# A change to a kernel

A Trainium2 kernel in raw Bass. Each change is traced through the code before it is run; then its result is given, and at the end why.

## The inputs

The reference program's inputs, by name, type and shape:

~~~text
L0_attn_a_x: float32 [4, 1024, 512]
L0_attn_a_Wqkv: float32 [512, 1536]
L0_attn_a_bqkv: float32 [1536]
L0_attn_a_Wo: float32 [512, 512]
L0_attn_a_bo: float32 [512]
L0_attn_b_W_in: float32 [5152, 512]
L0_attn_b_conv_w: float32 [4608, 1, 4]
L0_attn_b_conv_b: float32 [4608]
L0_attn_b_z_bias: float32 [512]
L0_attn_b_D: float32 [32]
L0_attn_b_W_out: float32 [512, 512]
L0_ffn_Wr: float32 [512, 8]
L0_ffn_br: float32 [8]
L0_ffn_Wd: float32 [8, 512, 16]
L0_ffn_bd: float32 [8, 16]
L0_ffn_Wu: float32 [8, 16, 512]
L0_ffn_bu: float32 [8, 512]
~~~

## The kernel

This version passes the check below. Parts that the changes do not touch are left out, as marked.

~~~python
from contextlib import ExitStack
import concourse.bass as bass
from concourse import mybir
F32 = mybir.dt.float32
F32R = mybir.dt.float32r
BF16 = mybir.dt.bfloat16
ALU = mybir.AluOpType
ACT = mybir.ActivationFunctionType
AX = mybir.AxisListType
P = 128
NB = 4
L = 1024
D = 512
TT = L // P
HALF = TT // 2
KT = D // P
HB = 512
HEADS, HS = 16, 32
GROUPS = HEADS * HS // P
SCALE = float(HS) ** -0.5
ORDER = [(0, 0), (0, 3), (0, 2), (0, 1), (1, 0), (1, 7), (1, 6), (1, 5), (1, 4), (1, 1), (1, 2), (1, 3)]
UNITS = len(ORDER)
SCORE_BANK = [2, 4, 2] + [4] * 7 + [2, 4]
BANK_FREE = [-1, 0, 1, 2, 4, 5, 6, 7, 8, 9, 3, 10]
AHEAD = {2: (0, 1, 2, 3), 3: (4, 5), 4: (6, 7), 5: (8, 9, 10, 11), 6: (12, 13), 7: (14, 15)}
TURN_AT = 9
PROJECT_AT = (4, 6, 8, 10)
MAX_BANK = [0, 1, 2, 3, 0, 2, 0, 2]
MAX_FREE = [-1, -1, 0, 0, 2, 4, 5, 6]
def span(u):
    c, s = ORDER[u]
    t0 = max(c * HB, s * P)
    return c, s, t0, (c + 1) * HB - t0
NEG = -1.0e30
STACK = 3 * HS
E, R = 8, 16
ER = E * R
ZC = ER + E
BONUS = 3.0 * (1.0 - 1 / 1250)
NH, NS, HD = 32, 64, 16
PAIRS = NH // 2
CONV_TILES = (D + 2 * NH * NS) // P
Z_TILE = CONV_TILES
A_ROW = (CONV_TILES + KT) * P
TAPS = 4
XZ_BANK = [0, 2, 4, 2, 0, 2, 4, 2]
NC = L // P
EPS = 1e-5
WIN = 256
class Signal:
    def __init__(self, sem, per):
        self.sem, self.per = sem, per
    def wait(self, eng, n, k):
        eng.wait_ge(self.sem, n * self.per + (k + 1))
class Chain:
    def __init__(self, eng, sem, per, n):
        self.eng, self.sem, self.per, self.n, self.k = eng, sem, per, n, 0
    def done(self, ins):
        self.k += 1
        ins.then_inc(self.sem, 1)
    def wait(self):
        self.eng.wait_ge(self.sem, self.n * self.per + self.k)
    def link(self, ins):
        self.done(ins)
        self.wait()
    def end(self):
        assert self.k == self.per, (self.sem, self.k, self.per)
def bc(ap, axis, n):
    a = ap.unsqueeze(axis)
    s = list(a.shape)
    s[axis] = n
    return a.broadcast_to(s)
def hybrid_layer(nc, x, Wqkv, bqkv, Wo, bo, W_in, conv_w, conv_b, z_bias, Dskip, W_out,
                 Wr, br, Wd, bd, Wu, bu, out):
    with ExitStack() as ctx:
        def sb(name, shape, dt=F32, at=ctx):
            return at.enter_context(nc.sbuf_tensor(name, shape, dt))
        def sem(name):
            return ctx.enter_context(nc.semaphore(name))
        def signal(name, per):
            return Signal(sem(name), per)
        in_dram = nc.dram_tensor("in_t", (CONV_TILES + KT, P, KT * P), F32, kind="Internal").ap()
        wout_dram = nc.dram_tensor("wout_t", (P, KT * D), F32, kind="Internal").ap()
        X = sb("X", [P, TT, D])
        uh = sb("uh", [P, KT, L], F32R)
        ul = sb("ul", [P, KT, L], F32R)
        with ExitStack() as c2:
            wo = sb("wo", [P, KT, D], at=c2)
        woh = sb("woh", [P, KT, D], F32R)
        with ExitStack() as c2:
            win_raw = sb("win_raw", [P, 2, 2, 2, KT, P], at=c2)
        win = sb("win", [P, 2, 2, 2, KT, P], F32R)
        wout_raw = win_raw[:, 0].rearrange("p w s k n -> p (w s k n)").rearrange("p (k d) -> p k d", k=KT)
        wol = win[:, 0].rearrange("p w s k n -> p (w s k n)").rearrange("p (k d) -> p k d", k=KT)
        ident = sb("ident", [P, P])
        identb = sb("identb", [P, P], BF16)
        mask_ts = sb("mask_ts", [P, P], BF16)
        mask_st = sb("mask_st", [P, P], BF16)
        tri = sb("tri", [P, P])
        after = sb("after", [P, P], F32R)
        onesr = sb("onesr", [P, P], F32R)
        ones = sb("ones", [P, P])
        before = sb("before", [P, E, E])
        halfs = sb("halfs", [P, TT])
        headof = sb("headof", [P, 2])
        bqk = sb("bqk", [P, 2 * GROUPS])
        bvb = sb("bvb", [P, D])
        bob = sb("bob", [P, D])
        bz = sb("bz", [P, ZC])
        conv = sb("conv", [P, CONV_TILES, TAPS + 1])
        zb = sb("zb", [P, KT])
        nzb = sb("nzb", [P, KT])
        dsk = sb("dsk", [P, KT])
# ... lines 114 to 122 left out
        ps = ctx.enter_context(nc.psum_tensor("ps", [P, 8, HB], F32))
# ... lines 124 to 145 left out
        wv_lo = signal("wv_lo", 1)
# ... lines 147 to 151 left out
        ln_rstd = signal("ln_rstd", 2)
# ... lines 153 to 160 left out
        s_qkw = sem("s_qkw")
        qkw_hi = signal("qkw_hi", 1)
        qkw_lo = signal("qkw_lo", 1)
        pj = signal("pj", 4)
        pj_hi = signal("pj_hi", 4)
        pj_lo = signal("pj_lo", 4)
        vg_done = signal("vg_done", 1)
        s_stack = [[sem(f"s_stack{i}_{hh}") for hh in range(2)] for i in range(2)]
        s_mrow = [sem(f"s_mrow{i}") for i in range(2)]
        a_pe = signal("a_pe", 16)
        a_max = signal("a_max", 16)
        m_pe = signal("m_pe", 1)
        m_act = signal("m_act", 1)
        st_pe = signal("st_pe", 12)
        ex = signal("ex", 12)
        pv = signal("pv", 12)
        o_copied = signal("o_copied", 2)
        o_rec = signal("o_rec", 2)
        o_scaled = signal("o_scaled", 2)
        z_pe = signal("z_pe", TT)
        z_dve = signal("z_dve", TT)
        g_in = signal("g_in", 2)
        g_exp = signal("g_exp", 2)
        g_w = signal("g_w", 2)
        t_pe = signal("t_pe", TT)
        t_act = signal("t_act", TT)
        u_pe = signal("u_pe", TT)
        u_add = signal("u_add", TT)
        al_pe = signal("al_pe", TT)
        al_dve = signal("al_dve", TT)
        sp_act = signal("sp_act", 3)
# ... lines 192 to 195 left out
        xzw_lo = signal("xzw_lo", 2 * KT)
# ... lines 197 to 205 left out
        cp_pool = signal("cp_pool", 1)
# ... lines 207 to 209 left out
        ar_pool = signal("ar_pool", 1)
        cd_act = signal("cd_act", 1)
        xp_pool = signal("xp_pool", 1)
        seg_pool = signal("seg_pool", 4)
        sel_pool = signal("sel_pool", 4)
        st_pool = signal("st_pool", 1)
# ... lines 216 to 232 left out
        s_ysave = sem("s_ysave")
        s_ma = sem("s_ma")
        s_xzc = sem("s_xzc")
        s_bcc = [sem(f"s_bcc{w}") for w in range(2)]
        s_gate = sem("s_gate")
        s_kone = sem("s_kone")
        s_bias = sem("s_bias")
        s_ze = sem("s_ze")
        s_zero = sem("s_zero")
        gate = signal("gate", KT)
        SIGNALS_OF = {
            "vector": [wout_lo, bcw_lo, ln_var, ln_xh, ln_lo, v_done, w_add, pj_lo, a_max, o_copied, o_rec, z_dve, g_in, g_w, u_add,
                       al_dve, a_dve, xz_dve, bc_dve, scan, m_dve, y_mid, y_dve, gate],
            "scalar": [wout_hi, wv_hi, qkw_hi, xzw_hi, bcw_hi, ln_hi, pj_hi, m_act, ex, g_exp, t_act, sp_act, dc_act, xz_act, xt_act, bc_act,
                       bt_act, ed_act, ds_act, dt_act, seg_act, cd_act],
            "gpsimd": [wv_lo, qkw_lo, xzw_lo, ln_rstd, vg_done, o_scaled, cp_pool, ar_pool, xp_pool, seg_pool, sel_pool, st_pool],
            "tensor": [ln_tp, v_pe, w_pe, pj, a_pe, m_pe, st_pe, pv, z_pe, t_pe, u_pe, al_pe, dc_pe,
                       xz_pe, xt_pe, bc_pe, bt_pe, ed_pe, ds_pe, dt_pe, seg_pe, g_pe, yb_pe, ya_pe],
        }
        def start(eng, name):
            for s in SIGNALS_OF[name]:
                eng.sem_inc(s.sem, 1)
        def barrier(eng, b):
            eng.sem_inc(s_tick, 1)
            eng.drain().then_inc(s_bar, 1)
            eng.wait_ge(s_bar, b * 5 + 10)
            eng.sem_inc(s_tick, 1)
        def first_barrier(eng):
            eng.drain().then_inc(s_bar, 1)
            eng.wait_ge(s_bar, 5)
            eng.sem_inc(s_tick, 1)
# ... lines 264 to 271 left out
        with ExitStack() as c:
            V = sb("V", [P, TT, D], at=c)
            VG = sb("VG", [P, TT, P], at=c)
            OT = sb("OT", [P, GROUPS, L], at=c)
# ... lines 276 to 279 left out
            QS = [sb(f"QS{i}", [STACK + 1, 2, L], F32R, at=c) for i in range(2)]
            KS = [sb(f"KS{i}", [STACK + 1, 2, L], F32R, at=c) for i in range(2)]
            EV = [[sb(f"EV{w}{i}", [P, L], F32R, at=c) for i in range(2)] for w in range(2)]
            PR = sb("PR", [P, 2, 2, HB], at=c)
            mneg = sb("mneg", [P, 2, TT], at=c)
            mrow = sb("mrow", [2 * TT, P], F32R, at=c)
            OS = sb("OS", [P, HB], at=c)
# ... lines 287 to 305 left out
        with ExitStack() as c:
# ... lines 307 to 314 left out
            CD = sb("CD", [P, NC, 2, P], at=c)
# ... lines 316 to 318 left out
            BT = sb("BT", [P, NC, P], at=c)
            LM = sb("LM", [P, 4, HB], at=c)
# ... lines 321 to 323 left out
            XP = sb("XP", [P, NC, 2, 2, HD], at=c)
# ... lines 325 to 331 left out
            SB_ = sb("SB", [P, NC, 2, HD], at=c)
# ... lines 333 to 342 left out
        LOADS = 50
        def stack(eng, hf, which=(0, 1)):
            for hh in range(2):
                j = 2 * hf + hh
                for w in which:
                    for r, part in enumerate(((0, 1, 0), (0, 0, 1))[w]):
                        eng.dma_start((QS, KS)[w][hf][r * HS:(r + 1) * HS, hh, :].bitcast(F32),
                                      EV[w][part][j * HS:(j + 1) * HS, :].bitcast(F32)).then_inc(s_stack[hf][hh], 16)
        @block.sync
        def _(sp):
            def load(dst, src, s=s_load):
                sp.dma_start(dst, src, allow_slow_non_contiguous=True).then_inc(s, 16)
            sp.sem_inc(s_ysave, 64)
            def load_rows(n, par):
                sp.dma_start(rows[:, par, :, :], W_in[bass.ds(n * D, D), :].rearrange("(r p) d -> p r d", p=P)
                             ).then_inc(s_pre_in[par], 16)
# ... lines 359 to 384 left out
            def group_weights(g):
                for w in range(2):
                    sp.dma_start(win_raw[:, 0, w, 1],
                                 Wqkv[:, bass.ds(g * P + w * D, P)].rearrange("(k p) n -> p k n", p=P)).then_inc(s_qkw, 16)
            def first_weights():
                sp.dma_start(wv_raw[:, 1], Wqkv[:, 2 * D:3 * D].rearrange("(k p) n -> p k n", p=P)).then_inc(s_wv, 16)
                group_weights(0)
# ... lines 392 to 402 left out
            with sp.Fori(0, NB) as b:
# ... lines 404 to 409 left out
                def maxima(g, hf):
                    m_act.wait(sp, b * 8 + g * 2 + hf, 1)
                    sp.dma_start(QS[hf][STACK:STACK + 1, :, :].bitcast(F32), mrow[:, :].bitcast(F32)).then_inc(s_mrow[hf], 16)
                pj_lo.wait(sp, b * 4, 2)
                stack(sp, 0, (0,))
# ... lines 415 to 430 left out
                def xz_weights(t):
                    r = (0 if t % 2 else Z_TILE) + t // 2
                    sp.dma_start(win_raw[:, t % 2, 0, 1].rearrange("p k n -> p (k n)"), in_dram[r]).then_inc(s_xz[t % 2], 16)
                def pair_weights(j, par, w):
                    sp.dma_start(win_raw[:, par, w, 1].rearrange("p k n -> p (k n)"),
                                 in_dram[bass.ds(j + (KT + w * PAIRS), 1)].rearrange("a p f -> p (a f)")).then_inc(s_bc[par], 16)
# ... lines 437 to 448 left out
                def save_y(j, q):
                    if q == 0:
                        gate.wait(sp, b, m_)
                        sp.sem_inc(s_tick, 1)
                    y_dve.wait(sp, b * PAIRS + j, 1)
                    for c4 in range(4):
                        sp.dma_start(yt[q * 32:(q + 1) * 32, :].rearrange("p (a c l) -> p a c l", a=2, c=4)[:, :, c4, :],
                                     y1[c4 * 32:(c4 + 1) * 32, :, :]).then_inc(s_ysave, 16)
# ... lines 457 to 484 left out
        def _(pe):
# ... lines 486 to 511 left out
            def three(dst, hi_l, lo_l, hi_r, lo_r, first, last):
                pe.matmul(dst, hi_l, hi_r, start=first, stop=False)
                pe.matmul(dst, hi_l, lo_r, start=False, stop=False)
                return pe.matmul(dst, lo_l, hi_r, start=False, stop=last)
            def turn(n, t):
                ln_xh.wait(pe, n, t + 1)
                if t >= 2:
                    ln_lo.wait(pe, n, t - 1)
                for k in range(KT):
                    i = pe.transpose(ps[:, t % 2, k * P:(k + 1) * P], xh[:, t % 2, k * P:(k + 1) * P], ident[:, :])
                i.then_inc(ln_tp.sem, 1)
            def by_tile(n, product):
                for t in range(TT + 1):
                    if t < TT:
                        turn(n, t)
                    if t >= 1:
                        ln_lo.wait(pe, n, t)
                        product(t - 1, slice((t - 1) * P, t * P))
            def experts(n, f):
                def logits(t, tok):
                    if t >= 2:
                        z_dve.wait(pe, f, t - 1)
                    for k in range(KT):
                        i = three(ps[:, 2 + t % 2, 0:WIN], uh[:, k, tok], ul[:, k, tok],
                                  wdr[:, k, 0:WIN], wdr[:, k, ZC:ZC + WIN], k == 0, k == KT - 1)
                    i.then_inc(z_pe.sem, 1)
                by_tile(n, logits)
                for t in range(TT + 1):
                    if t < TT:
# ... lines 541 to 544 left out
                        pe.transpose(ps[:, t % 2, 0:P], hg[:, t, :], ident[:, :])
                        pe.transpose(ps[0:3 * E, t % 2, P:2 * P], w3[:, t, :].bitcast(F32), ident[:, :]).then_inc(t_pe.sem, 1)
                    if t >= 1:
                        q = t - 1
# ... lines 549 to 551 left out
                        pe.matmul(ps[:, 4 + q % 4, :], hgT[:, q % 2, :], wu[:, :], start=True, stop=False)
                        pe.matmul(ps[:, 4 + q % 4, :], w3T[:, q % 2, :], bu3[:, :], start=False, stop=True).then_inc(u_pe.sem, 1)
            def row_product(product, n, ready_before, ready):
                def part(t, k):
                    return product(ps[:, t % 4, :], k, t * P, k == 0, k == KT - 1)
# ... lines 557 to 569 left out
            with pe.Fori(0, NB) as b:
                def values(t, tok):
                    if t == 0:
                        wv_lo.wait(pe, b, 1)
                    if t >= 2:
                        v_done.wait(pe, b, t - 1)
                    for k in range(KT):
                        i = three(ps[:, 2 + t % 2, :], uh[:, k, tok], ul[:, k, tok], wv[:, 0, k, :], wv[:, 1, k, :],
                                  k == 0, k == KT - 1)
                    i.then_inc(v_pe.sem, 1)
                by_tile(b * 4, values)
                def project(g, ch, first=False):
                    w, c = ch // 2, ch % 2
                    if ch == 0:
                        qkw_lo.wait(pe, b * 4 + g, 1)
                    elif not first:
                        pj_lo.wait(pe, b * 4 + g, ch)
                    cols = slice(c * HB, (c + 1) * HB)
                    for k in range(KT):
                        i = three(ps[:, 4 + ch if first else 7, :], win[:, 0, w, 0, k, :], win[:, 0, w, 1, k, :],
                                  uh[:, k, cols], ul[:, k, cols], k == 0, k == KT - 1)
                    i.then_inc(pj.sem, 1)
                def scores_a(p, slot, occ, t16):
                    hh, t = t16 // TT, t16 % TT
                    if t == 0:
                        pe.wait_ge(s_stack[slot][hh], occ * 96 + 96)
                    free = MAX_FREE[t] + hh * TT
                    if free > 0:
# ... lines 598 to 601 left out
                        m = min(HB, n - c)
                        diag = c + m == n
                        i = pe.matmul(ps[:, b0 + c // HB, 0:m], QS[slot][0:STACK, hh, t * P:(t + 1) * P],
                                      KS[slot][0:STACK, hh, c:c + m], start=True, stop=not diag)
                        if diag:
                            i = pe.matmul(ps[:, b0 + c // HB, m - P:m], identb[:, :], mask_ts[:, :], start=False, stop=True)
                    i.then_inc(a_pe.sem, 1)
                def turn_maxima(p):
                    a_max.wait(pe, p, 16)
                    pe.transpose(ps[0:2 * TT, 0, 0:P], mneg[:, :, :].rearrange("p h t -> p (h t)"), ident[:, :]).then_inc(m_pe.sem, 1)
                def scores_b(p, slot, occ, u):
                    c, s, t0, n = span(u)
                    if u == 0:
                        pe.wait_ge(s_mrow[slot], occ * 16 + 16)
                    ex.wait(pe, p, BANK_FREE[u])
                    diag = s * P >= c * HB
                    for hh in range(2):
                        i = pe.matmul(ps[:, SCORE_BANK[u] + hh, 0:n], KS[slot][:, hh, s * P:(s + 1) * P],
                                      QS[slot][:, hh, t0:t0 + n], start=True, stop=not diag)
                        if diag:
                            i = pe.matmul(ps[:, SCORE_BANK[u] + hh, 0:P], identb[:, :], mask_st[:, :], start=False, stop=True)
                    i.then_inc(st_pe.sem, 1)
                def weigh(p, hf, u):
                    c, s, t0, n = span(u)
                    at = t0 - c * HB
                    ex.wait(pe, p, u + 1)
                    if s == 0:
                        o_copied.wait(pe, p, c)
                    last = u == UNITS - 1 or ORDER[u + 1][0] != c
                    for hh in range(2):
                        h = (2 * hf + hh) * HS
                        o, r = hf * 64 + hh * HS, (1 - hf) * 64 + hh * HS
                        pe.matmul(ps[o:o + HS, 6, at:at + n], VG[:, s, h:h + HS],
                                  PR[:, u % 2, hh, 0:n], start=(s == 0), stop=last)
                        i = pe.matmul(ps[r:r + HS, 6, at:at + n], ones[:, 0:HS],
                                      PR[:, u % 2, hh, 0:n], start=(s == 0), stop=last)
                    i.then_inc(pv.sem, 1)
                for ch in range(4):
                    project(0, ch, True)
                for t16 in range(16):
                    scores_a(b * 8, 0, b * 4, t16)
                turn_maxima(b * 8)
                pe.wait_ge(s_kone, b * 2 + 2)
                scores_b(b * 8, 0, b * 4, 0)
                for last in (False, True):
                    with (pe.Fori(0, GROUPS - 1) if not last else ExitStack()) as i_:
                        g = GROUPS - 1 if last else i_
                        for hf in range(2):
# ... lines 650 to 652 left out
                            for u in range(UNITS):
# ... lines 654 to 659 left out
                                if u == 0:
                                    vg_done.wait(pe, p, 1)
                                weigh(p, hf, u)
                                if ahead:
                                    for t16 in AHEAD.get(u, ()):
                                        if t16 == 2:
                                            ex.wait(pe, p, 3)
                                        scores_a(p + 1, 1 - hf, occ + hf, t16)
                                if hf == 0 and not last and u in PROJECT_AT:
                                    project(g + 1, PROJECT_AT.index(u))
                pe.wait_ge(s_wo, b * 16 + 16)
                row_product(lambda dst, k, t0, first, end:
                            pe.matmul(dst, OT[:, k, t0:t0 + P], wo[:, k, :], start=first, stop=end),
                            b * 2, lambda: o_scaled.wait(pe, b * 8 + 5, 2), lambda: o_scaled.wait(pe, b * 8 + 7, 2))
                experts(b * 4 + 1, b * 2)
                def decay_logits(t, tok):
                    if t >= 2:
                        al_dve.wait(pe, b, t - 1)
                    for k in range(KT):
                        i = three(ps[:, 2 + t % 2, 0:WIN], uh[:, k, tok], ul[:, k, tok],
                                  waw[:, k, 0:WIN], waw[:, k, NH:NH + WIN], k == 0, k == KT - 1)
                    i.then_inc(al_pe.sem, 1)
                by_tile(b * 4 + 2, decay_logits)
                def decays():
                    a_dve.wait(pe, b, 1)
                    for at, lhs in ((0, after), (WIN, onesr)):
                        for part, src in enumerate((ah, al)):
                            i = pe.matmul(ps[:, 6, at:at + NC * NH], lhs[:, :], src[:, :, :].rearrange("p c h -> p (c h)"),
                                          start=(part == 0), stop=(part == 1))
                    i.then_inc(dc_pe.sem, 1)
                def turn_x(t):
                    xz_dve.wait(pe, b, 2 * t + 2)
                    if t >= 1:
                        xt_act.wait(pe, b, t)
                    else:
                        dc_act.wait(pe, b, 1)
                    for c in range(NC):
                        i = pe.transpose(ps[:, 6 + c // 4, (c % 4) * P:(c % 4 + 1) * P],
                                         xT[:, t, c * P:(c + 1) * P], ident[:, :])
                    i.then_inc(xt_pe.sem, 1)
                for t in range(2 * KT):
                    xzw_lo.wait(pe, b, t + 1)
                    if t == 1:
                        al_dve.wait(pe, b, TT)
# ... lines 704 to 712 left out
                    elif t >= 2 and t % 2 == 0:
                        turn_x(t // 2 - 1)
                def project_half(n, occ, par, w, c, first=False):
                    if w == 0 and c == 0:
                        bcw_lo.wait(pe, n, 1)
                    if c == 0 and not first:
                        bc_dve.wait(pe, n - 1, w + 1)
                    for k in range(KT):
                        i = three(ps[:, 2 * w + c, :], win[:, par, w, 0, k, :], win[:, par, w, 1, k, :],
                                  uh[:, k, c * HB:(c + 1) * HB], ul[:, k, c * HB:(c + 1) * HB],
                                  k == 0, k == KT - 1)
                    if c:
                        i.then_inc(bc_pe.sem, 1)
                def quarter(c):
                    return slice((c % 4) * 32, (c % 4 + 1) * 32), slice((c // 4) * P, (c // 4 + 1) * P)
                def mix(n, par, ahead):
                    def project_ahead(w, c):
                        if ahead is not None:
                            project_half(n + 1, ahead, 1 - par, w, c)
                    def segment(q):
                        seg_pool.wait(pe, n, q + 1)
                        if q == 1:
                            ed_act.wait(pe, n, 1)
                        if q >= 2:
                            seg_act.wait(pe, n, q - 1)
                        for part, src in enumerate((segh, segl)):
                            i = pe.matmul(ps[:, 4 + 3 * (q % 2), :], after[:, :],
                                          src[:, q % 2, :], start=(part == 0), stop=(part == 1))
                        i.then_inc(seg_pe.sem, 1)
                    def inner(q):
                        if q == 0:
                            cd_act.wait(pe, n, 1)
                        if q == 1:
                            dt_act.wait(pe, n, 1)
                        if q >= 2:
                            m_dve.wait(pe, n, q - 1)
                        for c in (2 * q, 2 * q + 1):
                            i = pe.matmul(ps[:, 5 + q % 2, (c % 2) * WIN:(c % 2 + 1) * WIN], Bt[:, par, c * P:(c + 1) * P],
                                          CD[:, c, :, :].rearrange("p h t -> p (h t)"), start=True, stop=True)
                        i.then_inc(g_pe.sem, 1)
# ... lines 753 to 755 left out
                    for c in range(NC):
                        i = pe.transpose(ps[:, 4 + c // 4, (c % 4) * P:(c % 4 + 1) * P], Bt[:, par, c * P:(c + 1) * P], ident[:, :])
                        if c % 4 == 3:
                            i.then_inc(bt_pe.sem, 1)
                    ar_pool.wait(pe, n, 1)
                    for c in range(NC):
                        rows_, cols = quarter(c)
# ... lines 763 to 784 left out
                    seg_act.wait(pe, n, 3)
                    st_pool.wait(pe, n, 1)
                    for c in range(NC):
                        rows_, cols = quarter(c)
# ... lines 789 to 791 left out
                    m_dve.wait(pe, n, 4)
                    xp_pool.wait(pe, n, 1)
                    for c in range(NC):
                        rows_, cols = quarter(c)
# ... lines 796 to 818 left out
        def _(act):
# ... lines 820 to 837 left out
            def turn(n):
                for t in range(TT):
                    ln_tp.wait(act, n, t + 1)
                    act.copy(uh[:, :, t * P:(t + 1) * P],
                             ps[:, t % 2, :].rearrange("p (k n) -> p k n", k=KT)).then_inc(ln_hi.sem, 1)
            def experts(n, f):
                def exponentials(h):
                    hs = slice(h * HALF, (h + 1) * HALF)
                    g_in.wait(act, f, h + 1)
                    act.activation(gex[:, hs, :], ge_[:, hs, :], ACT.Exp).then_inc(g_exp.sem, 1)
# ... lines 848 to 857 left out
            def group_hi(n):
                act.wait_ge(s_qkw, n * 32 + 32)
                act.copy(win[:, 0, :, 0], win_raw[:, 0, :, 1]).then_inc(qkw_hi.sem, 1)
            def wout_split():
                act.wait_ge(s_wout, b * 16 + 16)
                act.copy(woh[:, :, :], wout_raw).then_inc(wout_hi.sem, 1)
            def pair_hi(n, par, occ):
                act.wait_ge(s_bc[par], occ * 32 + 32)
                act.copy(win[:, par, :, 0], win_raw[:, par, :, 1]).then_inc(bcw_hi.sem, 1)
            with act.Fori(0, NB) as b:
# ... lines 868 to 872 left out
                def project_hi(g, ch, first):
                    w, c = ch // 2, ch % 2
                    if ch == 0 and not first:
                        for i in range(2):
                            for hh in range(2):
                                act.wait_ge(s_stack[i][hh], (b * 4 + g) * 96)
                    pj.wait(act, b * 4 + g, ch + 1)
                    act.sem_inc(s_tick, 1)
                    act.activation(EV[w][0][:, c * HB:(c + 1) * HB], ps[:, 4 + ch if first else 7, :], ACT.Identity,
                                   bias=bqk[:, w * GROUPS:w * GROUPS + 1] if first else
                                   bqk[:, bass.ds(g + w * GROUPS, 1)]).then_inc(pj_hi.sem, 1)
                def maxima(p, prev_slot, prev_occ):
                    m_pe.wait(act, p, 1)
                    if prev_slot is not None:
                        act.wait_ge(s_mrow[prev_slot], prev_occ * 16 + 16)
                    act.copy(mrow[:, :], ps[0:2 * TT, 0, 0:P]).then_inc(m_act.sem, 1)
# ... lines 889 to 893 left out
                for last in (False, True):
                    with (act.Fori(0, GROUPS - 1) if not last else ExitStack()) as i_:
                        g = GROUPS - 1 if last else i_
                        for hf in range(2):
                            p = b * 8 + g * 2 + hf
                            for u in range(UNITS):
                                n = span(u)[3]
                                st_pe.wait(act, p, u + 1)
                                act.activation(PR[:, u % 2, :, 0:n], ps[:, SCORE_BANK[u]:SCORE_BANK[u] + 2, 0:n], ACT.Exp, scale=SCALE).then_inc(ex.sem, 1)
                                if u == TURN_AT and not (last and hf):
                                    maxima(p + 1, hf, b * 4 + g)
# ... lines 905 to 909 left out
                def xz_hi(t):
                    act.wait_ge(s_xz[t % 2], (b * 4 + (t // 2 + 1)) * 16)
                    act.copy(win[:, t % 2, 0, 0], win_raw[:, t % 2, 0, 1]).then_inc(xzw_hi.sem, 1)
# ... lines 913 to 917 left out
                sp_act.wait(act, b, 1)
                act.activation(a_abs[:, :, :], a_abs[:, :, :], ACT.Exp, scale=-1.0).then_inc(sp_act.sem, 1)
                sp_act.wait(act, b, 2)
                act.activation(a_abs[:, :, :], a_abs[:, :, :], ACT.Ln, bias=1.0).then_inc(sp_act.sem, 1)
                def wide(bank):
                    return ps[:, bank:bank + 2, :].rearrange("p a c -> p (a c)")
                def tokens_of_x(m):
                    xt_pe.wait(act, b, m + 1)
                    act.copy(Xtok[:, :, m * P:(m + 1) * P],
                             wide(6).rearrange("p (c n) -> p c n", c=NC)).then_inc(xt_act.sem, 1)
# ... lines 928 to 949 left out
                def tap(n, par, w):
                    if w == 0:
                        cp_pool.wait(act, n, 1)
                    bc_pe.wait(act, n, w + 1)
                    act.activation((Bt, Ct)[w][:, par, :], wide(2 * w), ACT.Identity, scale=cpt[:, par, w, TAPS - 1:TAPS],
                                   bias=cpt[:, par, w, TAPS:TAPS + 1]).then_inc(bc_act.sem, 1)
# ... lines 956 to 970 left out
                    def segment(q):
                        seg_pe.wait(act, n, q + 1)
                        act.activation(LM[:, q, :], ps[:, 4 + 3 * (q % 2), :], ACT.Exp).then_inc(seg_act.sem, 1)
# ... lines 974 to 1002 left out
        def _(dve):
# ... lines 1004 to 1036 left out
            def lo(n, t):
                ln_hi.wait(dve, n, t + 1)
                tok = slice(t * P, (t + 1) * P)
                dve.tensor_tensor(ul[:, :, tok], ps[:, t % 2, :].rearrange("p (k n) -> p k n", k=KT),
                                  uh[:, :, tok].bitcast(F32), ALU.subtract).then_inc(ln_lo.sem, 1)
            def center(n, t):
                if t % HALF == 0:
                    ln_rstd.wait(dve, n, t // HALF + 1)
                if t >= 2:
                    ln_tp.wait(dve, n, t - 1)
                dve.tensor_scalar(xh[:, t % 2, :], X[:, t, :], mv[:, t, 0:1], rstd[:, t:t + 1],
                                  ALU.subtract, ALU.mult).then_inc(ln_xh.sem, 1)
            def first_tiles(n):
                for t in range(2):
                    center(n, t)
            def by_tile(n, take, last_added=None):
                for t in range(TT):
                    if 1 <= t < TT - 1:
                        center(n, t + 1)
                    lo(n, t)
                    if t == 0 and last_added is not None:
                        last_added()
                        tile_stats(n, TT - 1)
                    if t >= 1:
                        take(t - 1)
            def add_tiles(n, product, added, bank, stats_of):
                for t in range(TT):
                    product.wait(dve, n, t + 1)
                    dve.tensor_tensor(X[:, t, :], ps[:, bank + t % 4, :], X[:, t, :], ALU.add).then_inc(added.sem, 1)
                    if stats_of is not None and t >= 1:
                        added.wait(dve, n, t)
                        tile_stats(stats_of, t - 1)
                        if t == HALF + 1:
                            first_tiles(stats_of)
            def experts(n, f, stats_of, last_added):
                ch = Chain(dve, s_gates, 26, f)
                def logits(t):
                    z_pe.wait(dve, f, t + 1)
                    dve.tensor_tensor(zf[:, t, :], ps[:, 2 + t % 2, 0:ZC], bz[:, :], ALU.add).then_inc(z_dve.sem, 1)
# ... lines 1076 to 1108 left out
            def wide(bank):
                return ps[:, bank:bank + 2, :].rearrange("p a c -> p (a c)")
            def pair_lo(n, par):
                bcw_hi.wait(dve, n, 1)
                dve.tensor_tensor(win[:, par, :, 1], win_raw[:, par, :, 1], win[:, par, :, 0].bitcast(F32),
                                  ALU.subtract).then_inc(bcw_lo.sem, 1)
            with dve.Fori(0, NB) as b:
                for par in range(2):
                    dve.wait_ge(s_pre_out[par], 5 * 16)
                def loaded_stats(t):
                    dve.wait_ge(s_x[t], b * 16 + 16)
                    tile_stats(b * 4, t)
                for t in range(HALF + 1):
                    loaded_stats(t)
                def value(t):
                    if t < 2:
                        loaded_stats(t + 6)
                    v_pe.wait(dve, b, t + 1)
                    dve.tensor_tensor(V[:, t, :], ps[:, 2 + t % 2, :], bvb[:, :], ALU.add).then_inc(v_done.sem, 1)
# ... lines 1128 to 1131 left out
                def project_lo(g, ch, first):
                    w, c = ch // 2, ch % 2
                    cols = slice(c * HB, (c + 1) * HB)
                    pj_hi.wait(dve, b * 4 + g, ch + 1)
                    dve.scalar_tensor_tensor(EV[w][1][:, cols], ps[:, 4 + ch if first else 7, :],
                                             bqk[:, w * GROUPS:w * GROUPS + 1] if first else bqk[:, bass.ds(g + w * GROUPS, 1)],
                                             EV[w][0][:, cols].bitcast(F32), ALU.add, ALU.subtract).then_inc(pj_lo.sem, 1)
                def maximum(p, t16):
                    hh, t = t16 // TT, t16 % TT
                    a_pe.wait(dve, p, t16 + 1)
                    b0 = MAX_BANK[t]
                    dve.tensor_reduce(mneg[:, hh, t:t + 1], wide(b0)[:, 0:(t + 1) * P], AX.X, ALU.max, negate=True).then_inc(a_max.sem, 1)
                def take(p, c):
                    pv.wait(dve, p, 4 if c == 0 else 12)
                    o_scaled.wait(dve, p, c)
                    dve.tensor_copy(OS[:, :], ps[:, 6, :]).then_inc(o_copied.sem, 1)
                def invert(p, hf, c, q, parts):
                    if q == 0:
                        o_copied.wait(dve, p, c + 1)
                    cols = slice(q * HB // parts, (q + 1) * HB // parts)
                    i = dve.reciprocal(rec[hf * 64:(hf + 1) * 64, cols], OS[(1 - hf) * 64:(2 - hf) * 64, cols])
                    if q == parts - 1:
                        i.then_inc(o_rec.sem, 1)
# ... lines 1155 to 1178 left out
                def decay_logit(t):
                    al_pe.wait(dve, b, t + 1)
                    dve.tensor_copy(a_raw[:, t, :], ps[:, 2 + t % 2, 0:NH]).then_inc(al_dve.sem, 1)
# ... lines 1182 to 1191 left out
                def taps(dst, src, par_of, ticks, sig):
                    for k in range(1, TAPS):
                        i = dve.scalar_tensor_tensor(dst[:, k:L], src[:, 0:L - k], par_of(TAPS - 1 - k),
                                                     dst[:, k:L], ALU.mult, ALU.add)
                        if k < TAPS - 1:
                            ticks.link(i)
                    i.then_inc(sig.sem, 1)
# ... lines 1199 to 1209 left out
                def conv_pair(n, par, w):
                    ch = Chain(dve, s_bcc[w], 2, n)
                    bc_act.wait(dve, n, w + 1)
                    taps((Bt, Ct)[w][:, par, :], wide(2 * w), lambda k: cpt[:, par, w, k:k + 1], ch, bc_dve)
                    ch.end()
                def mix(n, par, ahead, later):
                    def masked(q):
                        g_pe.wait(dve, n, q + 1)
                        sel_pool.wait(dve, n, q + 1)
                        dve.tensor_tensor(LM[:, q, :], ps[:, 5 + q % 2, :], LM[:, q, :], ALU.mult).then_inc(m_dve.sem, 1)
                    if ahead:
                        conv_pair(n + 1, 1 - par, 0)
                    masked(0)
                    dt_act.wait(dve, n, 1)
                    xp_pool.wait(dve, n, 1)
                    dve.tensor_tensor_scan(Sc[:, :, :].rearrange("p q c -> p (q c)"), E0[:, :, :, :].rearrange("p h q c -> p (h q c)"),
                                           dT[:, :, :].rearrange("p q c -> p (q c)"), 0.0, ALU.mult, ALU.add).then_inc(scan.sem, 1)
# ... lines 1227 to 1247 left out
                    def tile(a):
                        return a[:, one, :].rearrange("p a t -> p (a t)")
# ... lines 1250 to 1260 left out
                    with (dve.Fori(0, KT - 1) if not last else ExitStack()) as i_:
                        m = KT - 1 if last else i_
                        for q in range(4):
                            n = b * PAIRS + m * 4 + q
                            mix(n, q % 2, not (last and q == 3), not (last and q >= 2))
                            if last and q == 2:
                                wout_hi.wait(dve, b, 1)
                                dve.tensor_tensor(wol, wout_raw, woh[:, :, :].bitcast(F32), ALU.subtract).then_inc(wout_lo.sem, 1)
                        gate_tile(m, b * PAIRS + m * 4 + 3)
                add_tiles(b * 2 + 1, w_pe, w_add, 0, b * 4 + 3)
                experts(b * 4 + 3, b * 2 + 1, None, lambda: w_add.wait(dve, b * 2 + 1, TT))
                barrier(dve, b)
        @block.gpsimd
        def _(pool):
            start(pool, "gpsimd")
            fills = [(ident, 0.0), (identb, 0.0), (mask_ts, 0.0), (mask_st, 0.0), (tri, 1.0), (ones, 1.0),
                     (afterf, 1.0), (onesr, 1.0), (before, 1.0), (headof, 1.0), (halfs, -0.5)]
            for dst, value in fills:
                a = dst[tuple(slice(None) for _ in dst.shape)]
                if dst is onesr:
                    a = a.bitcast(F32)
                pool.memset(a, value).then_inc(s_mask, 1)
            pool.memset(wdr[:, :, 2 * ZC:].bitcast(F32), 0.0)
            pool.memset(waw[:, :, 2 * NH:].bitcast(F32), 0.0)
            pool.wait_ge(s_mask, len(fills))
            def select(dst, pattern, cm, base, op, fill):
                return pool.affine_select(out=dst, in_=dst, compare_op=op, fill=fill, base=base,
                                          pattern=pattern, channel_multiplier=cm)
            select(ident[:, :], [[-1, P]], 1, 0, ALU.not_equal, 1.0).then_inc(s_const, 1)
            select(identb[:, :], [[-1, P]], 1, 0, ALU.not_equal, 1.0)
            select(mask_ts[:, :], [[-1, P]], 1, 0, ALU.is_ge, NEG)
            select(mask_st[:, :], [[1, P]], -1, 0, ALU.is_ge, NEG)
            select(tri[:, :], [[1, P]], -1, 0, ALU.is_ge, 0.0)
            select(afterf[:, :], [[-1, P]], 1, 0, ALU.is_gt, 0.0).then_inc(s_mask, 1)
            pool.wait_ge(s_mask, len(fills) + 1)
            pool.tensor_copy(after[:, :], afterf[:, :])
            select(headof[:, 0:1], [[0, 1]], -1, NS - 1, ALU.is_ge, 0.0)
            select(headof[:, 1:2], [[0, 1]], 1, -NS, ALU.is_ge, 0.0)
            select(before[:, :, :], [[1, E], [-1, E]], 0, 0, ALU.is_gt, 0.0).then_inc(s_const, 1)
            with pool.Fori(0, 5) as i:
                for par in range(2):
                    n = i * 2 + par
                    pool.wait_ge(s_pre_ca, n * 2 + 5)
                    pool.wait_ge(s_pre_cd, n * 2 + 5)
                    pool.dma_start(in_dram[bass.ds(n * KT, KT)].rearrange("t p f -> p t f"),
                                   tiles[:, par]).then_inc(s_pre_out[par], 16)
            first_barrier(pool)
            def until(sig, n, k):
                sig.wait(pool, n, k)
                pool.sem_inc(s_tick, 1)
            def inverse_roots(n):
                for h in range(2):
                    until(ln_var, n, h + 1)
                    hs = slice(h * HALF, (h + 1) * HALF)
                    pool.tensor_tensor(rstd[:, hs], veps[:, hs], halfs[:, hs], ALU.pow).then_inc(ln_rstd.sem, 1)
            def lo_in_place(hi, lo, raw):
                return pool.tensor_tensor(lo, raw, hi.bitcast(F32), ALU.subtract)
            def group_lo(n):
                until(qkw_hi, n, 1)
                lo_in_place(win[:, 0, :, 0], win[:, 0, :, 1], win_raw[:, 0, :, 1]).then_inc(qkw_lo.sem, 1)
            with pool.Fori(0, NB) as b:
                for k in range(KT):
                    until(wv_hi, b, k + 1)
                    i = lo_in_place(wv[:, 0, k, :], wv[:, 1, k, :], wv_raw[:, 1, k, :])
                i.then_inc(wv_lo.sem, 1)
                inverse_roots(b * 4)
                until(ln_rstd, b * 4, 2)
# ... lines 1328 to 1332 left out
                def values(g, hf):
                    at = g * P + hf * 64
                    pool.tensor_copy(VG[:, :, hf * 64:(hf + 1) * 64],
                                     V[:, :, at:at + 64] if isinstance(g, int) else V[:, :, bass.ds(at, 64)]
                                     ).then_inc(vg_done.sem, 1)
                until(v_done, b, TT)
                for hf in range(2):
                    values(0, hf)
                for t in range(TT):
                    i = pool.tensor_tensor(X[:, t, :], X[:, t, :], bob[:, :], ALU.add)
                i.then_inc(s_bias, 1)
                pool.wait_ge(s_bias, b + 1)
                pool.sem_inc(s_tick, 1)
                for last in (False, True):
                    with (pool.Fori(0, GROUPS - 1) if not last else ExitStack()) as i_:
                        g = GROUPS - 1 if last else i_
                        for hf in range(2):
                            p = b * 8 + g * 2 + hf
                            if hf == 0 and not last:
                                group_lo(b * 4 + g + 1)
                                until(qkw_lo, b * 4 + g + 1, 1)
                            for c in range(2):
                                until(o_rec, p, c + 1)
                                dst = OT[hf * 64:(hf + 1) * 64, g, c * HB:(c + 1) * HB] if last else \
                                    OT[hf * 64:(hf + 1) * 64, bass.ds(g, 1), c * HB:(c + 1) * HB].rearrange("p a t -> p (a t)")
                                pool.tensor_tensor(dst, OS[hf * 64:(hf + 1) * 64, :], rec[hf * 64:(hf + 1) * 64, :], ALU.mult).then_inc(o_scaled.sem, 1)
                                until(o_scaled, p, c + 1)
                            if not last:
                                values(g + 1, hf)
                                until(vg_done, p + 2, 1)
                inverse_roots(b * 4 + 1)
                inverse_roots(b * 4 + 2)
                for t in range(2 * KT):
                    until(xzw_hi, b, t + 1)
                    lo_in_place(win[:, t % 2, 0, 0], win[:, t % 2, 0, 1], win_raw[:, t % 2, 0, 1]).then_inc(xzw_lo.sem, 1)
                until(bcw_hi, b * PAIRS, 1)
                lo_in_place(win[:, 0, :, 0], win[:, 0, :, 1], win_raw[:, 0, :, 1]).then_inc(bcw_lo.sem, 1)
                pool.memset(XP[:, :, :, :, :], 0.0)
                pool.memset(SB_[:, :, :, :], 0.0)
                until(dc_act, b, 1)
                pool.memset(etot[:, 0, :], 0.0).then_inc(s_zero, 1)
                pool.wait_ge(s_zero, b + 1)
                pool.sem_inc(s_tick, 1)
                def taps_of(n, j, par):
                    pool.tensor_copy(cpt[:, par, 0, :], conv[:, bass.ds(j + KT, 1), :].rearrange("p a k -> p (a k)"))
                    pool.tensor_copy(cpt[:, par, 1, :], conv[:, bass.ds(j + KT + PAIRS, 1), :].rearrange("p a k -> p (a k)")
                                     ).then_inc(cp_pool.sem, 1)
                def mix(n, j, par):
                    two = bass.ds(j * 2, 2)
                    until(yb_pe, n, 0)
                    pool.tensor_copy(arep[:, :, :, :], bc(a_f[:, :, two], 3, HD))
                    pool.tensor_tensor(xd[:, :, :, :], Xtok[:, :, bass.ds(j * 2 * HD, 2 * HD)].rearrange("p c (h q) -> p c h q", h=2),
                                       bc(dec[:, :, two], 3, HD), ALU.mult).then_inc(ar_pool.sem, 1)
                    def segment(q):
                        if q >= 2:
                            until(seg_pe, n, q - 1)
                        for k, (dst, src) in enumerate(((segh, ah), (segl, al))):
                            i = pool.tensor_tensor(dst[:, q % 2, :].rearrange("p (c h t) -> p c h t", c=2, h=2),
                                                   bc(src[:, 2 * q:2 * q + 2, two].bitcast(F32), 3, P),
                                                   bc(bc(tri[:, :], 1, 2), 1, 2), ALU.mult)
                        i.then_inc(seg_pool.sem, 1)
                    def keep(q):
                        until(seg_act, n, q + 1)
                        v = LM[:, q, :].rearrange("p (c t) -> p c t", t=P)
                        pool.affine_select(out=v, in_=v, compare_op=ALU.is_ge, fill=0.0, base=0,
                                           pattern=[[0, 4], [1, P]], channel_multiplier=-1).then_inc(sel_pool.sem, 1)
                    segment(0)
                    segment(1)
                    until(ya_pe, n, 0)
                    for h in range(2):
                        pool.tensor_copy(XP[:, :, h, h, :], Xtok[:, :, bass.ds(j * 2 * HD + h * HD, HD)])
                    pool.tensor_copy(E0[:, :, :, :], bc(etot[:, :, two].rearrange("p c h -> p h c"), 2, HD)).then_inc(xp_pool.sem, 1)
                    segment(2)
                    keep(0)
# ... lines 1407 to 1409 left out
                    for h in range(2):
                        i = pool.tensor_scalar(SB_[:, 1:NC, h, :], Sc[:, h * HD:(h + 1) * HD, 0:NC - 1].rearrange("p q c -> p c q"),
                                               headof[:, h:h + 1], None, ALU.mult)
                    i.then_inc(st_pool.sem, 1)
                    keep(2)
                    keep(3)
# ... lines 1416 to 1430 left out
_INS = ["L0_attn_a_x", "L0_attn_a_Wqkv", "L0_attn_a_bqkv", "L0_attn_a_Wo", "L0_attn_a_bo", "L0_attn_b_W_in",
        "L0_attn_b_conv_w", "L0_attn_b_conv_b", "L0_attn_b_z_bias", "L0_attn_b_D", "L0_attn_b_W_out",
        "L0_ffn_Wr", "L0_ffn_br", "L0_ffn_Wd", "L0_ffn_bd", "L0_ffn_Wu", "L0_ffn_bu"]
def kernel(**inputs):
# ... lines 1435 to 1440 left out
    for name in _INS:
        a = _np.ascontiguousarray(inputs[name])
        arrays[f"in_{name}_dram"] = a
        args.append(nc.dram_tensor(f"in_{name}_dram", a.shape, _mybir.dt.from_np(a.dtype), kind="ExternalInput").ap())
    out = nc.dram_tensor("out_dram", (NB, L, D), _mybir.dt.float32, kind="ExternalOutput").ap()
# ... lines 1446 to 1449 left out
~~~

## The check

Each version is built for the chip and then run in the instruction-level simulator with its race detector on. The run must end, and the outputs must be finite and agree with the reference within bounds. A version can fail by a data race, a semaphore race, a deadlock, NaN or inf, wrong values, a read of memory that it has not written, or a refusal by the build. The simulator fills memory that was never written with NaN and refuses most reads of bytes that still belong to an earlier tile.

## Change 1, to the kernel above

~~~diff
--- before.py
+++ after.py
@@ -31,6 +31,7 @@
     c, s = ORDER[u]
     t0 = max(c * HB, s * P)
     return c, s, t0, (c + 1) * HB - t0
+DIAGONAL = [u for u in range(UNITS) if ORDER[u][1] * P >= ORDER[u][0] * HB]
 NEG = -1.0e30
 STACK = 3 * HS
 E, R = 8, 16
@@ -95,7 +96,6 @@
         ident = sb("ident", [P, P])
         identb = sb("identb", [P, P], BF16)
         mask_ts = sb("mask_ts", [P, P], BF16)
-        mask_st = sb("mask_st", [P, P], BF16)
         tri = sb("tri", [P, P])
         after = sb("after", [P, P], F32R)
         onesr = sb("onesr", [P, P], F32R)
@@ -173,6 +173,7 @@
         m_act = signal("m_act", 1)
         st_pe = signal("st_pe", 12)
         ex = signal("ex", 12)
+        keep_st = signal("keep_st", 8)
         pv = signal("pv", 12)
         o_copied = signal("o_copied", 2)
         o_rec = signal("o_rec", 2)
@@ -245,7 +246,7 @@
                        al_dve, a_dve, xz_dve, bc_dve, scan, m_dve, y_mid, y_dve, gate],
             "scalar": [wout_hi, wv_hi, qkw_hi, xzw_hi, bcw_hi, ln_hi, pj_hi, m_act, ex, g_exp, t_act, sp_act, dc_act, xz_act, xt_act, bc_act,
                        bt_act, ed_act, ds_act, dt_act, seg_act, cd_act],
-            "gpsimd": [wv_lo, qkw_lo, xzw_lo, ln_rstd, vg_done, o_scaled, cp_pool, ar_pool, xp_pool, seg_pool, sel_pool, st_pool],
+            "gpsimd": [wv_lo, qkw_lo, xzw_lo, ln_rstd, vg_done, o_scaled, keep_st, cp_pool, ar_pool, xp_pool, seg_pool, sel_pool, st_pool],
             "tensor": [ln_tp, v_pe, w_pe, pj, a_pe, m_pe, st_pe, pv, z_pe, t_pe, u_pe, al_pe, dc_pe,
                        xz_pe, xt_pe, bc_pe, bt_pe, ed_pe, ds_pe, dt_pe, seg_pe, g_pe, yb_pe, ya_pe],
         }
@@ -614,17 +615,16 @@
                     if u == 0:
                         pe.wait_ge(s_mrow[slot], occ * 16 + 16)
                     ex.wait(pe, p, BANK_FREE[u])
-                    diag = s * P >= c * HB
                     for hh in range(2):
                         i = pe.matmul(ps[:, SCORE_BANK[u] + hh, 0:n], KS[slot][:, hh, s * P:(s + 1) * P],
-                                      QS[slot][:, hh, t0:t0 + n], start=True, stop=not diag)
-                        if diag:
-                            i = pe.matmul(ps[:, SCORE_BANK[u] + hh, 0:P], identb[:, :], mask_st[:, :], start=False, stop=True)
+                                      QS[slot][:, hh, t0:t0 + n], start=True, stop=True)
                     i.then_inc(st_pe.sem, 1)
                 def weigh(p, hf, u):
                     c, s, t0, n = span(u)
                     at = t0 - c * HB
                     ex.wait(pe, p, u + 1)
+                    if u in DIAGONAL:
+                        keep_st.wait(pe, p, DIAGONAL.index(u) + 1)
                     if s == 0:
                         o_copied.wait(pe, p, c)
                     last = u == UNITS - 1 or ORDER[u + 1][0] != c
@@ -1273,7 +1273,7 @@
         @block.gpsimd
         def _(pool):
             start(pool, "gpsimd")
-            fills = [(ident, 0.0), (identb, 0.0), (mask_ts, 0.0), (mask_st, 0.0), (tri, 1.0), (ones, 1.0),
+            fills = [(ident, 0.0), (identb, 0.0), (mask_ts, 0.0), (tri, 1.0), (ones, 1.0),
                      (afterf, 1.0), (onesr, 1.0), (before, 1.0), (headof, 1.0), (halfs, -0.5)]
             for dst, value in fills:
                 a = dst[tuple(slice(None) for _ in dst.shape)]
@@ -1289,7 +1289,6 @@
             select(ident[:, :], [[-1, P]], 1, 0, ALU.not_equal, 1.0).then_inc(s_const, 1)
             select(identb[:, :], [[-1, P]], 1, 0, ALU.not_equal, 1.0)
             select(mask_ts[:, :], [[-1, P]], 1, 0, ALU.is_ge, NEG)
-            select(mask_st[:, :], [[1, P]], -1, 0, ALU.is_ge, NEG)
             select(tri[:, :], [[1, P]], -1, 0, ALU.is_ge, 0.0)
             select(afterf[:, :], [[-1, P]], 1, 0, ALU.is_gt, 0.0).then_inc(s_mask, 1)
             pool.wait_ge(s_mask, len(fills) + 1)
@@ -1351,12 +1350,21 @@
                             if hf == 0 and not last:
                                 group_lo(b * 4 + g + 1)
                                 until(qkw_lo, b * 4 + g + 1, 1)
-                            for c in range(2):
+                            def keep(u):
+                                until(ex, p, u + 1)
+                                pool.affine_select(out=PR[:, u % 2, :, 0:P], in_=PR[:, u % 2, :, 0:P], compare_op=ALU.is_ge,
+                                                   fill=0.0, base=0, pattern=[[0, 2], [1, P]], channel_multiplier=-1
+                                                   ).then_inc(keep_st.sem, 1)
+                            def scale(c):
                                 until(o_rec, p, c + 1)
                                 dst = OT[hf * 64:(hf + 1) * 64, g, c * HB:(c + 1) * HB] if last else \
                                     OT[hf * 64:(hf + 1) * 64, bass.ds(g, 1), c * HB:(c + 1) * HB].rearrange("p a t -> p (a t)")
                                 pool.tensor_tensor(dst, OS[hf * 64:(hf + 1) * 64, :], rec[hf * 64:(hf + 1) * 64, :], ALU.mult).then_inc(o_scaled.sem, 1)
                                 until(o_scaled, p, c + 1)
+                            for u in DIAGONAL:
+                                keep(u)
+                            for c in range(2):
+                                scale(c)
                             if not last:
                                 values(g + 1, hf)
                                 until(vg_done, p + 2, 1)
~~~

### Trace

1. The hunks, in order.
- `DIAGONAL`: a new list of the units with `s * P >= c * HB`.
- The SBUF tensor `mask_st` is removed.
- A new signal `keep_st` has 8 increments per `p`, and it joins the "gpsimd" list of `start`.
- `scores_b`: the mask matmul onto `ps[:, SCORE_BANK[u] + hh, 0:P]` is removed; the score matmul has `start=True, stop=True` and carries `st_pe`.
- `weigh`: for diagonal units TensorE waits on `keep_st` before it reads `PR`.
- The fill and the `select` of `mask_st` are removed; `len(fills)` goes from 11 to 10.
- GpSimd loop: a new `keep(u)` waits on `ex` and rewrites `PR[:, u % 2, :, 0:P]` in place. All `keep` calls come first, then `scale(0)` and `scale(1)`, which use `o_rec`, `o_scaled`, `OS`, `rec` and `OT`.

2. `DIAGONAL` by hand, with `HB = 512`. For c = 0, units 0 to 3 have s = 0, 3, 2, 1, and all satisfy `s * 128 >= 0`. For c = 1 the condition is s >= 4: unit 4 has s = 0 (no), units 5 to 8 have s = 7, 6, 5, 4 (yes), units 9 to 11 have s = 1, 2, 3 (no). The list is [0, 1, 2, 3, 5, 6, 7, 8], eight entries, equal to the 8 of `keep_st`. `start` gives the initial 1, so `keep_st.wait(pe, p, k)` asks for `p * 8 + k + 1`: 2 for p = 0, u = 0, and 9 for p = 0, u = 8. The counts agree.

3. The fills. Both `s_mask` waits are written with `len(fills)`, so they become 10 and 11, matching ten memsets and the `afterf` select. The removed `select` carried no increment. The printed uses of `mask_st` are all removed. `identb` stays in use in `scores_a`.

4. Is the new operand legal and written? `PR` is an fp32 SBUF tensor, so GpSimd may access it. The view has shape [128, 2, 128] and the pattern `[[0, 2], [1, P]]` has counts 2 and 128. With `channel_multiplier=-1` it keeps column − partition >= 0, the condition of the old `mask_st`. The smallest diagonal width is n = 128 (u = 1: t0 = 384; u = 5: t0 = 896), so the Exp has written columns `0:P`, and `until(ex, p, u + 1)` orders the select after that write. Neighbouring selects are separated by `ex` waits and act within each partition.

5. The GpSimd order for one `p`: keep(0), keep(1), keep(2), keep(3), keep(5), keep(6), keep(7), keep(8), scale(0), scale(1). Each `until` is a blocking wait in that stream, so `scale(0)` is reached only after `until(ex, p, 9)` has passed. For p = 0 that is `ex >= 10`: the initial 1 plus the Exps of units 0 to 8.

6. What does TensorE need from `scale(0)`, and when? In `weigh(p, hf, 4)`, s = 0 and c = 1, so `o_copied.wait(pe, p, 1)` asks for `o_copied >= 2` at p = 0. That is `take(p, 0)`, which waits on `pv.wait(dve, p, 4)` and `o_scaled.wait(dve, p, 0)`, the latter `o_scaled >= 1`, met by the initial increment at p = 0 and by `scale(1)` of p − 1 later. So `weigh(p, 4)` does not depend on `scale(0)` of the same `p`. `take(p, 1)` waits on `pv >= p * 12 + 13` and `o_scaled.wait(dve, p, 1)`, so it needs `scale(0)` only after unit 11. TensorE waits for it at `weigh(p + 1, 0)` through `o_copied.wait(pe, p + 1, 0)`. No cycle forms through bank 6.

7. Can `ex` reach unit 8 without `scale(0)`? The Exp of unit u waits on `st_pe`; `scores_b` waits on `ex` at `BANK_FREE[u]`; `weigh` waits on `ex`, `keep_st`, `vg_done` and `o_copied`. `vg_done.wait(pe, p, 1)` for p = 2 asks for 4, given by `values(1, 0)` at the end of p = 0, earlier in the GpSimd stream. `scores_a(p + 1, ...)` at u = 2 to 7 needs `a_max` from VectorE. The VectorE functions `project_lo`, `maximum`, `take` and `invert` wait on GpSimd only through `o_scaled` in `take`: `take(p, 0)` needs p − 1, and `take(p, 1)` must follow unit 11. The order of those calls (lines 1155 to 1178) is left out. `project(g + 1, 0)` at u = 4 waits on `qkw_lo`, which `group_lo` increments before keep(0); the passing order also placed it before `scale(0)`, but now `weigh(p, 0)` waits behind it. `group_lo` needs `qkw_hi`, and the call sites of `group_hi`, and of `group_weights` in the loop, are left out. If ScalarE issued `group_hi` after an Exp that depends on `weigh(p, 0)`, the run would hang; the printed lines do not show this.

8. The boundary between trips. keep(0) of p + 1 follows `scale(1)` of p, which needs `o_rec`, thus `take(p, 1)`, thus unit 11 of p and `scale(0)`. `weigh(p + 1, 0)` comes after all of these. For p = 31 the last wait is `keep_st >= 31 * 8 + 9 = 257`, and the total is 1 + 256 = 257. The chain closes.

9. Can the Exp of unit u + 2 overwrite slot `u % 2` while keep(u) runs? That Exp waits on `st_pe` of `scores_b(u + 2)`, and it has no `pv` wait, so the reuse rests on `scores_b(u + 2)` standing behind `weigh(u)` in the TensorE stream (lines 654 to 659 left out). `weigh(u)` now waits for the completed keep(u), and the Trainium skill, "TensorE: Matmul & The Clock Gate", states that matmuls start and end in program order. The select lies inside the same window. Semaphore `keep_st` is incremented by one engine on completing instructions.

10. The values. What does the Exp now see above the diagonal? `QS[slot][:, ...]` includes row `STACK`, filled from `mrow`, the negated maxima. Those maxima come from `scores_a`, where `mask_ts` still adds `NEG` before `tensor_reduce(... ALU.max, negate=True)`, so they cover the allowed keys only. Before the change, masked entries entered the Exp at about −1e30. Now they enter as `SCALE * (score − causal max)`, which can be positive. For token 0 the maximum is one score, and a future key may exceed it by any amount. With `SCALE` = 0.177, fp32 Exp overflows once the raw difference passes about 88.7 / 0.177 = 501. The kernel carries q and k in hi and lo parts (`STACK = 3 * HS`) and runs a separate exact maximum pass, which points to scores of large magnitude; the input scale itself is not printed. An overflow writes inf into `PR`. The select replaces those entries with 0.0 afterwards, so the final output would be clean, but inf has appeared on the way, at the first unit of p = 0.

11. Weighing. The counts, the masks and the printed waits close, and no race is found; the riskiest access, the in-place select on `PR`, is closed by `until(ex, p, u + 1)` and `keep_st.wait`. A hang would need an unseen ordering. The one fault that follows from printed lines is the unmasked Exp with an unbounded positive argument, independent of schedule but dependent on the score scale. The forecast is inf in `PR` from the Exp of a diagonal unit, with a pass as the next most likely result.

Verdict before the run: it produces NaN or inf (chance of passing: 40 in 100).

### Result

The version failed with a data race.

~~~text
RaceCondition: Serialization hazard (Pool instruction with Q7 core 4 reading SBUF partitions 64-79 then Pool instruction with Q7 core 0 reading SBUF partitions 64-79): the earlier instruction is Pool instruction #76 and engine Pool is only synchronized with Pool instructions through #75 when the current instruction issues; two Q7 cores both reading, or both writing, the same 16 SBUF partitions at the same time can corrupt data and hang the Pool engine (seen on trn2 hardware). Make the Pool engine wait for the earlier instruction's completion before it issues the current one.
Earlier instruction:
I-7132 :  PL TensorScalarAffineSelect out=[dt.float32@PR_set:[[2048, 128], [512, 2], [1, 128]]] in=[R[Pool_zero], dt.float32@PR_set:[[2048, 128], [512, 2], [1, 128]]] base=0 pattern=[[0, 2], [1, 128]] channel_multiplier=-1 compare_op=AluOpType.is_ge fill_value=nan  update:S[keep_st]++1
Current instruction:
I-7139 :  PL TensorTensor out=[dt.float32@OT_set:R[Pool_tmp_7144][[4096, 64], [1, 512]]] in=[dt.float32@OS_set+32768:[[512, 64], [1, 512]], dt.float32@rec_set+32768:[[512, 64], [1, 512]]] op=AluOpType.mult  update:S[o_scaled]++1
~~~

## Trying a fix

The message pairs I-7132, Pool instruction #76, an affine_select on all 128 partitions of PR, with I-7139, scale's multiply, whose OS and rec start at partition 64. On partitions 64-79 the select uses core 4; the multiply, counted from its start partition, uses core 0. With hf = 1, keep(8) is followed by scale(0), whose until(o_rec, p, 1) rests on take(p, 0), hence on pv for units 0 to 3. Nothing there waits for keep(8), so Pool is synchronized through #75 only. The new loop of keep calls before scale set this off. A repair must complete keep(8) before the multiply: keep_st >= p * 8 + 9, one wait after the loop. Between keeps the cores match; scale, values and group_lo already end in waits.

~~~diff
--- before.py
+++ after.py
@@ -1364,4 +1364,5 @@
                             for u in DIAGONAL:
                                 keep(u)
+                            until(keep_st, p, len(DIAGONAL))
                             for c in range(2):
                                 scale(c)
~~~

The wait asks for keep_st >= p * 8 + 9, exactly the initial 1 plus all eight selects of this and each earlier p, so keep(8) is complete before either multiply. It waits only on work already issued by Pool and can add no cycle. What remains is the unseen placing of group_hi, later Pool pairs, and an unmasked Exp that could overflow before the select replaces it. None is shown by the message, so a pass is likely. Chance of passing: 85 in 100.

The patched version passed the check.

The pass confirms the added wait as the cure for the pair in the message; the patched version was not run on a chip. The message does not name the unit of I-7132. That it is `keep(8)` leans on the order in left-out lines; a wait for all eight selects covers any of them. All of the change is kept. At hf = 0 the wait is more than needed, since operands from partition 0 give select and multiply the same cores. No further place to mend shows in the printed lines, and the run does not measure the Exp arguments.

## Why change 1 failed

The deciding rule, from the Trainium skill, "GPSIMD Engine Reference", is that consecutive Pool instructions are no barrier between Q7 cores; the message extends it to two reads of the same partitions, even in different tensors. Before the change, GpSimd had waited on its own earlier work before each `OT` multiply, through `s_bias`, `qkw_lo`, `o_scaled` or `vg_done`. The message reports corruption and hangs seen on trn2; a chip was not run.

The trace in hindsight. Step 5 listed "keep(8), scale(0), scale(1)" and tested that order only for deadlock. Step 4 compared selects only with selects ("act within each partition"). No step asked whether `keep(8)` completes before the `OT` multiply, which starts at partition `hf * 64`, so step 11's "no race is found" left that pair out. The printed code showed the pattern: GpSimd waits on its own increments all around that multiply, and `keep` came without such a wait on `keep_st`.

Step 10 stated "inf has appeared on the way" while admitting that the input scale is not printed. The patched version has the same unmasked Exp and passes, so it does not fail the check on these inputs; larger scores were not run. Step 11 made that overflow its forecast and called it "the one fault that follows from printed lines"; that is false, since the missing wait between `keep` and `scale` follows from them. The counts of `keep_st` in steps 2 and 8 hold.

To carry over. When two GpSimd instructions have different Q7 cores both reading, or both writing, the same 16 partitions, as operands with different start partitions can, check that a wait for the earlier one's completion or an explicit drain stands on GpSimd before it issues the later one, even if they touch different tensors. The wait may be on the earlier one's own semaphore, or on one that is raised only after it has completed. Waits of an engine on its own increments in the surrounding code mark places where a new neighbour may need the same wait.
